# A change to a kernel

A Trainium2 kernel in Tile for eight cores. Each change is traced through the code before it is run; then its result is given, and at the end why.

## The inputs

From the reference program:

~~~python
kernel_name = 'mk_flamingo_gated_d1_seqx_r4_896e5e'
~~~

The reference program's inputs, by name, type and shape, before any split over the cores:

~~~text
x: bfloat16 [32, 256, 256]
ctx_1024: bfloat16 [32, 256, 256]
g_xattn: bfloat16 [1]
g_ffn: bfloat16 [1]
L0_xattn_Wq: bfloat16 [256, 256]
L0_xattn_bq: bfloat16 [256]
L0_xattn_Wk: bfloat16 [256, 256]
L0_xattn_bk: bfloat16 [256]
L0_xattn_Wv: bfloat16 [256, 256]
L0_xattn_bv: bfloat16 [256]
L0_xattn_Wo: bfloat16 [256, 256]
L0_xattn_bo: bfloat16 [256]
L0_ffn_w_gate: bfloat16 [768, 256]
L0_ffn_w_up: bfloat16 [768, 256]
L0_ffn_w_down: bfloat16 [256, 768]
~~~

## The kernel

This version passes the check below.

~~~python
import numpy as np
import ml_dtypes
import concourse.bass as bass
from concourse import mybir
from concourse.kernels.custom_comms.operand import get_peer_info
from concourse.libnrt import PhysicalAddress, logical_to_physical_core_id
F32 = mybir.dt.float32
BF = mybir.dt.bfloat16
I16 = mybir.dt.int16
U16 = mybir.dt.uint16
I8 = mybir.dt.int8
ALU = mybir.AluOpType
ACTF = mybir.ActivationFunctionType
AX = mybir.AxisListType
G8 = [list(range(8))]
W = 178
QMAX = 32767.0
def input_shard_spec():
    c = ("core_a", "core_b", "hbm")
    return {"x": (c, None, None), "ctx_1024": (c, None, None), "L0_ffn_w_gate": (c, None), "L0_ffn_w_up": (c, None), "L0_ffn_w_down": (None, c)}
def _consts():
    bf = ml_dtypes.bfloat16
    p = np.arange(128)
    ident = np.eye(128)
    perm = np.zeros((128, 128))
    perm[p, p ^ 8] = 1.0
    inv = 1.0 / 10000.0 ** (np.arange(0, 16, 2) / 16.0)
    f = np.arange(256)[:, None] * inv[None, :]
    emb = np.concatenate([f, f], -1)
    cos, sin = np.cos(emb).T, np.sin(emb).T
    sin = sin * np.where(np.arange(16) < 8, -1.0, 1.0)[:, None]
    cos, sin = np.tile(cos, (8, 1)), np.tile(sin, (8, 1))
    j = np.arange(W)
    m0 = (np.abs(p[:, None] - j[None]) <= 50)
    m1 = (np.abs(p[:, None] + 50 - j[None]) <= 50)
    mneg = np.where(np.concatenate([m0, m1], 1), 0.0, -240000.0)
    ones = np.zeros((128, 2, 32))
    ones[:, 0, :16] = 1
    ones[:, 1, 16:] = 1
    big = np.concatenate([ident, perm, cos, sin, mneg, ones.reshape(128, 64), m0 * 3.3e38, m1 * 3.3e38], 1).astype(bf)
    me = ((p // 16) % 2 == 0)
    f32 = np.concatenate([ident, np.stack([me, ~me], 1)], 1).astype(np.float32)
    return np.ascontiguousarray(big), np.ascontiguousarray(f32)
def kernel(tc, ins, outs):
    nc = tc.nc
    strict = [0]
    class Ordered:
        def __init__(self, eng):
            self.eng, self.last = eng, None
        def __getattr__(self, k):
            f = getattr(self.eng, k)
            def call(*a, **kw):
                r = f(*a, **kw)
                if strict[0]:
                    if self.last is not None and hasattr(r, "ins"):
                        tc.add_manual_dep(r.ins, self.last.ins.name, mybir.DependencyInfo(mybir.DependencyClass.NoSync, mybir.DependencyReason.DATA), reason="order")
                    if strict[0] == 1:
                        self.last = r
                return r
            return call
    V, S, P, T = Ordered(nc.vector), Ordered(nc.scalar), nc.gpsimd, Ordered(nc.tensor)
    out = outs[0]
    big_np, f32_np = _consts()
    cb_d = nc.inline_tensor(big_np, name="cbig")
    cf_d = nc.inline_tensor(f32_np, name="cf32")
    NB = big_np.shape[1]
    with tc.sbuf_pool(name="c", bufs=1) as cp, tc.sbuf_pool(name="w", bufs=3) as wp, tc.psum_pool(name="ps", bufs=1) as pp:
        n = [0]
        def bigps(dt=F32, cols=1024):
            n[0] += 1
            return pp.tile([128, cols], dt, name=f"b{n[0]}", tag="big", bufs=3)
        def sps(shape, dt=F32):
            n[0] += 1
            return pp.tile(shape, dt, name=f"s{n[0]}", tag="g", bufs=2)
        def after(x, y):
            tc.add_manual_dep(x.ins, y.ins.name, mybir.DependencyInfo(mybir.DependencyClass.NoSync, mybir.DependencyReason.DATA), reason="order")
        table = [None, None]
        def act(o, i, f, **kw):
            r = S.activation(o, i, f, **kw)
            tc.add_manual_dep(r.ins, table[0].ins.name, mybir.DependencyInfo(mybir.DependencyClass.NoSync, mybir.DependencyReason.DATA), reason="act table")
            table[1] = r
            return r
        def load_table(name):
            r = S.preload_act_table_set(name)
            if table[1] is not None:
                tc.add_manual_dep(r.ins, table[1].ins.name, mybir.DependencyInfo(mybir.DependencyClass.NoSync, mybir.DependencyReason.DATA), reason="act table")
            table[0] = r
        g2 = cp.tile([128, 2], BF, name="g2")
        xt = cp.tile([128, 8, 256], BF, name="xt")
        ct = cp.tile([128, 8, 256], BF, name="ct", tag="L2")
        wn = cp.tile([128, 4, 2, 256], BF, name="wn")
        cb = cp.tile([128, NB], BF, name="cb")
        cf = cp.tile([128, 130], F32, name="cf")
        b6 = cp.tile([4, 128], BF, name="b6")
        b2 = cp.tile([2, 128], BF, name="b2")
        bo = cp.tile([128, 256], BF, name="bo")
        wff = cp.tile([128, 704], BF, name="wff")
        def lw(i, k):
            nc.scalar.dma_start(out=wn[:, i], in_=ins["L0_xattn_" + k].rearrange("(c p) f -> p c f", p=128))
        def lx(dst, k, h):
            nc.sync.dma_start(out=dst[:, 4 * h : 4 * h + 4], in_=ins[k][2 * h : 2 * h + 2].rearrange("b (h p) f -> p (b h) f", p=128))
        lx(xt, "x", 0)
        lw(0, "Wk")
        nc.sync.dma_start(out=cb[:, 0:256], in_=cb_d[:, 0:256])
        lw(1, "Wq")
        lx(ct, "ctx_1024", 0)
        for i, k in enumerate(("bk", "bq", "bv")):
            nc.gpsimd.dma_start(out=b6[2 * i : 2 * i + 2, :] if i < 2 else b2[:], in_=ins["L0_xattn_" + k].rearrange("(c p) -> c p", p=128))
        nc.sync.dma_start(out=cb[:, 256:], in_=cb_d[:, 256:])
        lw(2, "Wv")
        nc.sync.dma_start(out=cf[:], in_=cf_d[:, :])
        lx(xt, "x", 1)
        lx(ct, "ctx_1024", 1)
        lw(3, "Wo")
        load_table("natural_log_exp_and_others")
        vp = cp.tile([128, 8, 8, 2, 32], BF, name="vp", tag="L1")
        V.memset(vp[:], 0.0)
        V.memset(wff[96:128, 0:512], 0.0)
        for i, k in enumerate(("g_xattn", "g_ffn")):
            nc.gpsimd.dma_start(out=g2[:, i : i + 1], in_=ins[k][:].partition_broadcast(128))
        nc.gpsimd.dma_start(out=bo[:], in_=ins["L0_xattn_bo"][:].partition_broadcast(128))
        for i, k in enumerate(("w_gate", "w_up")):
            nc.gpsimd.dma_start(out=wff[0:96, i * 256 : i * 256 + 256], in_=ins["L0_ffn_" + k][:, :])
        nc.gpsimd.dma_start(out=wff[:, 512:704].rearrange("p (c f) -> p c f", f=96), in_=ins["L0_ffn_w_down"].rearrange("(c p) f -> p c f", p=128))
        ident, perm = cb[:, 0:128], cb[:, 128:256]
        tab = cb[:, 256:768].rearrange("p (v f) -> p v f", v=2)
        mneg = cb[:, 768 : 768 + 2 * W]
        ones2 = cb[:, 768 + 2 * W : 768 + 2 * W + 64].rearrange("p (a b) -> p a b", a=2)
        mask = cb[:, 832 + 2 * W : 832 + 4 * W]
        identf, me = cf[:, 0:128], cf[:, 128:130]
        onesf = cp.tile([1, 128], F32, name="onesf")
        V.memset(onesf[:], 1.0)
        wT = cp.tile([128, 4, 2, 2, 256], BF, name="wT")
        def wtrans(i, eng):
            nv = 2 if i < 2 else 1
            ps = bigps(BF, 2048)[:, 0 : nv * 512] if nv == 2 else sps([128, 512], BF)[:]
            for v in range(nv):
                for kc in range(2):
                    for oc in range(2):
                        o = v * 512 + kc * 256 + oc * 128
                        T.transpose(ps[:, o : o + 128], wn[:, i, oc, kc * 128 : kc * 128 + 128], perm if v else ident)
            eng(wT[:, i, 0:nv].rearrange("p v k f -> p (v k f)"), ps)
        cT = cp.tile([128, 2, 1024], BF, name="cT", tag="L4")
        xT = cp.tile([128, 2, 1024], BF, name="xT")
        def trans_half(src, dst, h, eng):
            ps = sps([128, 2, 512], BF)
            for kc in range(2):
                for t in range(4):
                    T.transpose(ps[:, kc, t * 128 : t * 128 + 128], src[:, 4 * h + t, kc * 128 : kc * 128 + 128], ident)
            eng(dst[:, :, h * 512 : h * 512 + 512], ps[:])
        half = cp.tile([128, 2], F32, name="half")
        V.memset(half[:], -0.5)
        def ln_tiles(nt):
            n[0] += 1
            return cp.tile([128, nt, 6], F32, name=f"st{n[0]}"), cp.tile([128, nt, 2], F32, name=f"mv{n[0]}"), cp.tile([128, nt], F32, name=f"rs{n[0]}")
        def ln_stats(k, src, t0, tr):
            st, mv, rs = k
            for t in tr:
                V.bn_stats(st[:, t], src[:, t0 + t])
                V.bn_aggr(mv[:, t], st[:, t])
        def ln_rs(k, slow=False):
            st, mv, rs = k
            V.tensor_scalar_add(rs[:], mv[:, :, 1], 1e-5)
            if slow:
                P.tensor_tensor(out=rs[:], in0=rs[:], in1=half[:, 0:2], op=ALU.pow)
            else:
                act(rs[:], rs[:], ACTF.Ln)
                act(rs[:], rs[:], ACTF.Exp, scale=-0.5)
        def ln_out(k, src, dst, t0, tr):
            st, mv, rs = k
            for t in tr:
                V.tensor_scalar(out=dst[:, t0 + t], in0=src[:, t0 + t], scalar1=mv[:, t, 0:1], scalar2=rs[:, t : t + 1], op0=ALU.subtract, op1=ALU.mult)
        def layernorm(src, dst, t0, nt, slow=False):
            k = ln_tiles(nt)
            ln_stats(k, src, t0, range(nt))
            ln_rs(k, slow)
            ln_out(k, src, dst, t0, range(nt))
        xn = cp.tile([128, 8, 256], BF, name="xn", tag="L3")
        strict[0] = 1
        l0, l1 = ln_tiles(4), ln_tiles(4)
        wtrans(0, S.copy)
        ln_stats(l0, xt, 0, range(4))
        ln_rs(l0)
        trans_half(ct, cT, 0, V.tensor_copy)
        bps = sps([128, 4], BF)
        T.transpose(bps[:], b6[:], ident[0:4, 0:4])
        wtrans(1, S.copy)
        bcol = cp.tile([128, 6], BF, name="bcol")
        V.tensor_copy(bcol[:, 0:4], bps[:])
        ln_out(l0, xt, xn, 0, (0,))
        bps2 = sps([128, 8])
        T.matmul(bps2[:, 0:4], lhsT=ident, rhs=bcol[:, 0:4], start=True, stop=True)
        T.matmul(bps2[:, 4:8], lhsT=perm, rhs=bcol[:, 0:4], start=True, stop=True)
        bias = cp.tile([128, 2, 4], F32, name="bias")
        V.tensor_copy(bias[:].rearrange("p a b -> p (a b)"), bps2[:])
        ln_out(l0, xt, xn, 0, (1, 2, 3))
        kqT = cp.tile([128, 2, 2, 1024], BF, name="kqT")
        kT, qT = kqT[:, 0], kqT[:, 1]
        kE = cp.tile([128, 2, 2, 1024], BF, name="kE")
        last_add = [None]
        def qk_mm(i, h, blk, ps=None, vs=(0, 1)):
            src = (cT, xT)[i]
            if ps is None:
                ps = bigps()
            for v in vs:
                for kc in range(2):
                    T.matmul(ps[:, v * 512 : v * 512 + 512], lhsT=wT[:, i, v, kc, blk * 128 : blk * 128 + 128], rhs=src[:, kc, h * 512 : h * 512 + 512], start=kc == 0, stop=kc == 1)
            return ps
        def qk_evac(i, blk, ps):
            n[0] += 1
            tk = wp.tile([128, 2, 2, 2, 256], BF, name=f"tk{n[0]}", tag="A", bufs=3)
            for v in range(2):
                act(tk[:, 1, v], ps[:, v * 512 : v * 512 + 512].rearrange("p (a b) -> p a b", a=2), ACTF.Identity, bias=bias[:, v, i * 2 + blk : i * 2 + blk + 1])
            return tk
        def qk_rope(i, h, blk, tk):
            dst = (kT, qT)[i]
            t, kb = tk[:, 0], tk[:, 1]
            V.tensor_tensor(out=t, in0=kb, in1=tab.unsqueeze(2).to_broadcast([128, 2, 2, 256]), op=ALU.mult)
            qk_sum(i, h, blk, t)
        def qk_sum(i, h, blk, t):
            hs = slice(h * 512, h * 512 + 512)
            d = (kT, qT)[i][:, blk, hs]
            last_add[0] = V.tensor_add(d.rearrange("p (a b) -> p a b", a=2), t[:, 0], t[:, 1])
            if i == 0:
                for par in range(2):
                    (P if h else V).tensor_scalar(out=kE[:, par, blk, hs], in0=d, scalar1=me[:, par : par + 1], scalar2=1.0, op0=ALU.mult, op1=ALU.mult)
        def qk(i, h, blk, on_act):
            ps = qk_mm(i, h, blk)
            qk_rope(i, h, blk, qk_evac(i, blk, ps))
        def vproj(t0):
            ps = sps([128, 2, 256])
            for t in range(2):
                for kc in range(2):
                    T.matmul(ps[:, t], lhsT=cT[:, kc, (t0 + t) * 128 : (t0 + t) * 128 + 128], rhs=wT[:, 2, 0, kc], start=kc == 0, stop=kc == 1)
            p5 = ps[:].rearrange("p t (a b d) -> p t a b d", b=2, d=16)
            for par in range(2):
                V.tensor_copy(vp[:, t0 : t0 + 2, :, par, par * 16 : par * 16 + 16], p5[:, :, :, par])
        oT = cp.tile([128, 2, 1024], BF, name="oT")
        pex = {}
        last_o = [None]
        gd = cp.tile([128, 256], F32, name="gd")
        P.memset(gd[:], 0.0)
        def scores(b, blk):
            for par in range(2):
                tiles = [bigps(), bigps()]
                on_pe = par == 0 or b >= 2
                for rg in range(4 if on_pe else 0):
                    o = (rg % 2) * 512
                    T.matmul(tiles[rg // 2][:, o : o + 2 * W], lhsT=ident, rhs=mneg, start=True, stop=False, skip_group_check=True)
                for kt in range(2):
                    for rg in range(4):
                        o = (rg % 2) * 512 + kt * W
                        T.matmul(
                            tiles[rg // 2][:, o : o + W],
                            lhsT=kE[32 * rg : 32 * rg + 32, par, blk, b * 256 + kt * 128 : b * 256 + kt * 128 + 128],
                            rhs=qT[32 * rg : 32 * rg + 32, blk, b * 256 + kt * 78 : b * 256 + kt * 78 + W],
                            start=not on_pe, stop=kt == 1 or not on_pe, skip_group_check=True,
                        )
                for rp in range(2):
                    n[0] += 1
                    e = wp.tile([128, 1024], BF, name=f"e{n[0]}", tag="E", bufs=10)[:, 0 : 4 * W].rearrange("p (a b) -> p a b", a=2)
                    act(e, tiles[rp][:].rearrange("p (a b) -> p a b", a=2)[:, :, 0 : 2 * W], ACTF.Exp, scale=0.25)
                    if not on_pe:
                        V.tensor_tensor(out=e, in0=e, in1=mask.unsqueeze(1).to_broadcast([128, 2, 2 * W]), op=ALU.min)
                    pex[b, blk, par, rp] = e
        def pvs(b, blk):
            pv = sps([128, 512])
            for par in range(2):
                for kt in range(2):
                    for vd in range(2):
                        for rg in range(4):
                            T.matmul(
                                pv[32 * rg : 32 * rg + 32, vd * 256 + kt * 78 : vd * 256 + kt * 78 + W],
                                lhsT=ones2[:, par] if vd else vp[:, b * 2 + kt, blk * 4 + rg, par],
                                rhs=pex[b, blk, par, rg // 2][:, rg % 2, kt * W : kt * W + W],
                                start=(par == 0 and kt == 0 and vd == 0),
                                stop=(par == 1 and kt == 1 and vd == 1),
                                skip_group_check=True,
                                tile_position=(0, 32 * rg),
                            )
            ln = wp.tile([128, 256], F32, name="ln", bufs=2)
            ri = wp.tile([128, 256], F32, name="ri", bufs=2)
            act(ln[:], pv[:, 256:512], ACTF.Ln)
            act(ri[:], ln[:], ACTF.Exp, scale=-1.0)
            last_o[0] = V.tensor_tensor(out=oT[:, blk, b * 256 : b * 256 + 256], in0=pv[:, 0:256], in1=ri[:], op=ALU.mult)
            P.tensor_tensor(out=ln[:], in0=ln[:], in1=ln[:], op=ALU.mult)
            P.tensor_tensor(out=gd[:], in0=gd[:], in1=ln[:], op=ALU.add)
        xb = cp.tile([128, 8, 256], F32, name="xb")
        tbo = cp.tile([128, 256], F32, name="tbo")
        th = cp.tile([128, 2], F32, name="th")
        x1 = cp.tile([128, 8, 256], F32, name="x1")
        xn2 = cp.tile([128, 8, 256], BF, name="xn2")
        xnT = cp.tile([128, 2, 1024], BF, name="xnT")
        st1 = cp.tile([128, 4], F32, name="st1")
        def oproj_mm(b):
            ps = sps([128, 2, 256])
            for blk in range(2):
                for u in range(2):
                    T.matmul(ps[:, u], lhsT=oT[:, blk, (2 * b + u) * 128 : (2 * b + u) * 128 + 128], rhs=wT[:, 3, 0, blk], start=blk == 0 and u == 0, stop=blk == 1, skip_group_check=True)
            return ps
        def add_x(ps, t, u):
            V.scalar_tensor_tensor(out=x1[:, t + u], in0=ps[:, u], scalar=th[:, 0:1], in1=xb[:, t + u], op0=ALU.mult, op1=ALU.add)
        def oproj(b, slow=False):
            ps = oproj_mm(b)
            for u in range(2):
                add_x(ps, 2 * b, u)
            layernorm(x1, xn2, 2 * b, 2, slow)
        def slow_attention(b, blk):
            fo = oT[:].rearrange("p b f -> p (b f)")
            stage = sqa[:].bitcast(BF)
            ks, qs, vs = stage[:, 0, 0:512].rearrange("p (a f) -> p a f", a=2), stage[:, 0, 512:768], stage[:, 1, 0:512].rearrange("p (t f) -> p t f", t=2)
            S.copy(ks, kE[:].rearrange("p a b f -> p a (b f)")[:, :, bass.ds(blk * 1024 + b * 256, 256)])
            S.copy(qs, qT.rearrange("p b f -> p (b f)")[:, bass.ds(blk * 1024 + b * 256, 256)])
            for kt in range(2):
                S.copy(vs[:, kt], vp[:].rearrange("p t h a f -> p (t h a f)")[:, bass.ds(b * 1024 + blk * 256 + kt * 512, 256)])
            for qt in range(2):
                pv = sps([128, 128])
                for rg in range(4):
                    for par in range(2):
                        r = slice(32 * rg, 32 * rg + 32)
                        ps = sps([128, W])
                        T.matmul(ps[:], lhsT=qs[r, 128 * qt : 128 * qt + 128], rhs=ks[r, par, 78 * qt : 78 * qt + W], start=True, stop=True)
                        n[0] += 1
                        sf = wp.tile([128, 1024], F32, name=f"a{n[0]}", tag="A", bufs=3)
                        ew = wp.tile([128, 1024], BF, name=f"e{n[0]}", tag="E", bufs=10)
                        s = sf[:, 0:W]
                        mx, sm = sf[:, 200:201], sf[:, 201:202]
                        V.scalar_tensor_tensor(out=s, in0=mneg[:, qt * W : qt * W + W], scalar=1e25, in1=ps[:], op0=ALU.mult, op1=ALU.add)
                        V.tensor_reduce(out=mx, in_=s, axis=AX.X, op=ALU.max)
                        S.activation(mx, mx, ACTF.Identity, scale=-0.25)
                        S.activation(s, s, ACTF.Exp, scale=0.25, bias=mx, accum_out=sm)
                        V.reciprocal(sm, sm)
                        P.memset(ew[:, 0:256], 0.0)
                        S.activation(ew[:, 78 * qt : 78 * qt + W], s, ACTF.Identity, scale=sm)
                        pt = bigps(BF, 2048)
                        for kt in range(2):
                            T.transpose(pt[:, kt * 128 : kt * 128 + 128], ew[:, kt * 128 : kt * 128 + 128], ident)
                        S.copy(ew[:, 256:512], pt[:, 0:256])
                        for kt in range(2):
                            T.matmul(
                                pv[r, :],
                                lhsT=vs[:, kt, rg * 64 + par * 32 : rg * 64 + par * 32 + 32],
                                rhs=ew[:, 256 + kt * 128 : 384 + kt * 128],
                                start=(par == 0 and kt == 0),
                                stop=(par == 1 and kt == 1),
                                skip_group_check=True,
                                tile_position=(0, 32 * rg),
                            )
                S.copy(fo[:, bass.ds(blk * 1024 + b * 256 + qt * 128, 128)], pv[:])
        def xmax(b):
            V.tensor_reduce(out=st1[:, b : b + 1], in_=xn2[:, 2 * b : 2 * b + 2].rearrange("p a b -> p (a b)"), axis=AX.X, op=ALU.max, apply_absolute_value=True)
        def xtrans(b, stat=True):
            t = 2 * b
            if stat:
                xmax(b)
            ps = sps([128, 2, 256], BF)
            for u in range(2):
                for kc in range(2):
                    T.transpose(ps[:, kc, u * 128 : u * 128 + 128], xn2[:, t + u, kc * 128 : kc * 128 + 128], ident)
            S.copy(xnT[:, :, b * 256 : b * 256 + 256], ps[:])
        def warm(dm, k):
            for _ in range(k):
                T.matmul(dm[:, 0:512], lhsT=ident, rhs=cb[:, 0:512], start=True, stop=True)
        pk0 = qk_mm(0, 0, 0)
        ek0 = qk_evac(0, 0, pk0)
        ln_stats(l1, xt, 4, (0, 1))
        trans_half(xn, xT, 0, V.tensor_copy)
        pk1 = qk_mm(0, 0, 1, vs=(0,))
        qk_rope(0, 0, 0, ek0)
        pq0 = qk_mm(1, 0, 0)
        qk_mm(0, 0, 1, pk1, (1,))
        wtrans(2, V.tensor_copy)
        eq0 = qk_evac(1, 0, pq0)
        ek1 = qk_evac(0, 1, pk1)
        qk_rope(1, 0, 0, eq0)
        qk_rope(0, 0, 1, ek1)
        pq1 = qk_mm(1, 0, 1)
        eq1 = qk_evac(1, 1, pq1)
        strict[0] = 2
        qk_rope(1, 0, 1, eq1)
        scores(0, 0)
        vproj(0)
        ln_stats(l1, xt, 4, (2, 3))
        ln_rs(l1)
        ln_out(l1, xt, xn, 4, range(4))
        trans_half(ct, cT, 1, V.tensor_copy)
        scores(0, 1)
        vproj(2)
        e2 = cp.tile([128, 2], F32, name="e2")
        r = V.tensor_scalar(out=e2[:], in0=g2[:], scalar1=2.0, scalar2=60.0, op0=ALU.mult, op1=ALU.min)
        tc.add_manual_dep(r.ins, last_add[0].ins.name, mybir.DependencyInfo(mybir.DependencyClass.NoSync, mybir.DependencyReason.DATA), reason="order")
        act(e2[:], e2[:], ACTF.Exp)
        V.tensor_scalar_add(e2[:], e2[:], 1.0)
        V.reciprocal(e2[:], e2[:])
        V.tensor_scalar(out=th[:], in0=e2[:], scalar1=-2.0, scalar2=1.0, op0=ALU.mult, op1=ALU.add)
        pvs(0, 0)
        trans_half(xn, xT, 1, V.tensor_copy)
        qk(0, 1, 0, True)
        scores(1, 0)
        pvs(0, 1)
        wtrans(3, V.tensor_copy)
        bps = sps([128, 2], BF)
        T.transpose(bps[:], b2[:], ident[0:2, 0:2])
        V.tensor_copy(bcol[:, 4:6], bps[:])
        ps = sps([128, 256])
        for kc in range(2):
            T.matmul(ps[:], lhsT=bcol[:, 4 + kc : 5 + kc].to_broadcast([128, 128]), rhs=wT[:, 3, 0, kc], start=kc == 0, stop=kc == 1)
        V.tensor_tensor(out=tbo[:], in0=ps[:], in1=bo[:], op=ALU.add)
        V.tensor_scalar(out=tbo[:], in0=tbo[:], scalar1=th[:, 0:1], scalar2=None, op0=ALU.mult)
        def residual(b):
            P.tensor_tensor(out=xb[:, 2 * b : 2 * b + 2], in0=xt[:, 2 * b : 2 * b + 2], in1=tbo[:].unsqueeze(1).to_broadcast([128, 2, 256]), op=ALU.add)
        residual(0)
        qk(1, 1, 0, True)
        qk(0, 1, 1, True)
        scores(1, 1)
        residual(1)
        pvs(1, 0)
        qk(1, 1, 1, True)
        oproj(0)
        vproj(4)
        scores(2, 0)
        pvs(1, 1)
        residual(2)
        residual(3)
        xtrans(0)
        oproj(1)
        sblk = cp.tile([128, 22], F32, name="sblk")
        sinv = cp.tile([128, 22], F32, name="sinv")
        wq8 = cp.tile([128, 22, 32], I8, name="wq8")
        wdq = cp.tile([128, 704], BF, name="wdq")
        w3 = wff[:].rearrange("p (b k) -> p b k", k=32)
        first = V.tensor_reduce(out=sblk[:], in_=w3, axis=AX.X, op=ALU.max, apply_absolute_value=True)
        V.tensor_scalar(out=sblk[:], in0=sblk[:], scalar1=1.0 / 7.0, scalar2=1e-12, op0=ALU.mult, op1=ALU.max)
        V.reciprocal(sinv[:], sblk[:])
        V.tensor_tensor(out=wq8[:], in0=w3, in1=sinv[:].unsqueeze(2).to_broadcast([128, 22, 32]), op=ALU.mult)
        V.tensor_tensor(out=wdq[:].rearrange("p (b k) -> p b k", k=32), in0=wq8[:], in1=sblk[:].unsqueeze(2).to_broadcast([128, 22, 32]), op=ALU.mult)
        tc.add_manual_dep(first.ins, last_add[0].ins.name, mybir.DependencyInfo(mybir.DependencyClass.NoSync, mybir.DependencyReason.DATA), reason="order")
        vproj(6)
        scores(2, 1)
        pvs(2, 0)
        xtrans(1)
        scores(3, 0)
        pvs(2, 1)
        sgu_w = cp.tile([128, 4, 96], BF, name="sgu_w")
        sd_w = cp.tile([16, 1536], BF, name="sd_w")
        wgu = cp.tile([128, 4, 8, 96], BF, name="wgu")
        wdT = cp.tile([128, 6, 256], BF, name="wdT")
        def send_gu():
            ps = sps([128, 4, 96], BF)
            for i in range(4):
                T.transpose(ps[:, i], wdq[0:96, i * 128 : i * 128 + 128], ident[0:96, 0:96])
            V.tensor_copy(sgu_w[:], ps[:])
            with tc.collective(replica_groups=G8, shared_outs=[wgu[:]], sems=1) as cc:
                inc = cc.remote_dma_broadcast_einops(wgu[:], sgu_w[:], remote_sem=cc.sems[0], repeat="R p a f -> S p a R f")
                cc.wait_inc(cc.sems[0], inc, acquire=[wgu[:]])
        def send_down():
            for hf in range(2):
                ps = bigps(BF, 2048)[0:16, 0:768]
                for c in range(3):
                    for oc in range(2):
                        o = 512 + oc * 96
                        T.transpose(ps[:, c * 256 + oc * 128 : c * 256 + oc * 128 + 128], wdq[:, o : o + 96].rearrange("p (j c) -> p c j", c=6)[:, 3 * hf + c], ident)
                S.copy(sd_w[:, hf * 768 : hf * 768 + 768], ps)
            wd2 = wdT[:].rearrange("p c f -> p (c f)")
            with tc.collective(replica_groups=G8, shared_outs=[wd2], sems=1) as cc:
                inc = cc.remote_dma_broadcast_einops(wd2, sd_w[:], remote_sem=cc.sems[0], repeat="R j f -> S (R j) f")
                cc.wait_inc(cc.sems[0], inc, acquire=[wd2])
        oproj(2)
        scores(3, 1)
        send_gu()
        pvs(3, 0)
        pvs(3, 1)
        strict[0] = 1
        dm = bigps()
        ps = oproj_mm(3)
        kl = ln_tiles(2)
        for u in range(2):
            add_x(ps, 6, u)
        for u in range(2):
            V.bn_stats(kl[0][:, u], x1[:, 6 + u])
        for u in range(2):
            V.bn_aggr(kl[1][:, u], kl[0][:, u])
        xtrans(2, False)
        ln_rs(kl)
        xmax(2)
        warm(dm, 7)
        load_table("exp_and_others")
        for u in range(2):
            V.tensor_scalar(out=xn2[:, 6 + u], in0=x1[:, 6 + u], scalar1=kl[1][:, u, 0:1], scalar2=kl[2][:, u : u + 1], op0=ALU.subtract, op1=ALU.mult)
        xmax(3)
        xtrans(3, False)
        def gsend(loc, k):
            nm = f"gm{n[0]}"
            n[0] += 1
            ev = cp.tile([128, 8, k], F32, name=nm + "e")
            lm = cp.tile([128, k], F32, name=nm + "l")
            with tc.collective(replica_groups=G8, shared_outs=[ev[:]], sems=1) as cc:
                (recv,) = cc.sems
                inc = cc.remote_dma_broadcast_einops(ev[:], loc[:], remote_sem=recv, repeat="R p f -> S p R f")
                cc.wait_inc(recv, inc, acquire=[ev[:]])
            return nm, ev, lm, k
        def gfinish(g, fill=None):
            nm, ev, lm, k = g
            n[0] += 1
            V.tensor_reduce(out=lm[:], in_=ev[:].rearrange("p r k -> p k r"), axis=AX.X, op=ALU.max)
            row = cp.tile([128, k], F32, name=f"{nm}r{n[0]}")
            ps = sps([128, k, 128])
            for i in range(k):
                T.matmul(ps[:, i], lhsT=lm[:, i : i + 1].to_broadcast([128, 128]), rhs=identf, start=True, stop=True)
            if fill is not None:
                fill()
            V.tensor_reduce(out=row[:], in_=ps[:], axis=AX.X, op=ALU.max)
            return row
        tiny = {}
        def sc(nm, dt=F32, k=1):
            if nm not in tiny:
                tiny[nm] = cp.tile([128, k], dt, name=nm)
            return tiny[nm]
        def ts(o, i, s1, s2, op0, op1):
            return V.tensor_scalar(out=o[:], in0=i, scalar1=s1, scalar2=s2, op0=op0, op1=op1)
        def scratch(dt=BF):
            n[0] += 1
            return wp.tile([128, 1024], dt, name=f"e{n[0]}", tag="E", bufs=10)
        def rowmax(src, acc, op=ALU.max):
            ab = scratch()
            return V.tensor_scalar(out=ab[:], in0=src, scalar1=1.0, scalar2=None, op0=ALU.mult, op1=op, accum_out=acc)
        def absval(src):
            ab = scratch()
            V.tensor_scalar(out=ab[:].bitcast(U16), in0=src.bitcast(U16), scalar1=0x7FFF, scalar2=None, op0=ALU.bitwise_and)
            return ab
        def accmax(ab, acc):
            V.tensor_scalar(out=ab[:], in0=ab[:], scalar1=1.0, scalar2=None, op0=ALU.mult, op1=ALU.max, accum_out=acc)
        def absmax(src, acc):
            accmax(absval(src), acc)
        def redmax(st, nm):
            l = sc(nm)
            V.tensor_reduce(out=l[:], in_=st, axis=AX.X, op=ALU.max)
            return l
        xi = cp.tile([128, 2, 1024], I16, name="xi", tag="L2")
        xq = cp.tile([128, 2, 1024], BF, name="xq", tag="L4")
        lx1 = sc("lx1")
        def quant_x(between=False):
            V.tensor_reduce(out=lx1[:], in_=st1[:], axis=AX.X, op=ALU.max)
            g_x = gsend(lx1, 1)
            if between:
                send_down()
                warm(dm, 3)
            gx = gfinish(g_x)
            if between:
                warm(dm, 3)
                strict[0] = 0
            sx, isx = sc("sx"), sc("isx")
            ts(sx, gx[:, 0:1], 1.0 / QMAX, 1e-12, ALU.mult, ALU.max)
            V.reciprocal(isx[:], sx[:])
            prev = None
            for h in range(2):
                hs = slice(h * 512, h * 512 + 512)
                r = V.tensor_scalar(out=xi[:, :, hs], in0=xnT[:, :, hs], scalar1=isx[:], scalar2=None, op0=ALU.mult)
                if prev is not None:
                    after(r, prev)
                prev = V.tensor_copy(xq[:, :, hs], xi[:, :, hs])
        gb = cp.tile([128, 2, 6, 1024], BF, name="gb", tag="L5")
        gq = gb[:, 0].bitcast(I16)
        uq = gb[:, 1].bitcast(I16)
        stm = [cp.tile([128, 6], F32, name=f"stm{i}") for i in range(4)]
        sqa = cp.tile([128, 4, 1024], U16, name="sqa", tag="L7")
        hb = cp.tile([128, 6, 1024], BF, name="hb", tag="L6")
        pb = hb
        hq = hb[:].bitcast(I16)
        def project(i, c):
            ps = bigps()
            for kc in range(2):
                for h in range(2):
                    T.matmul(ps[:, h * 512 : h * 512 + 512], lhsT=wgu[:, i * 2 + kc].rearrange("p r f -> p (r f)").rearrange("p (m c) -> p c m", c=6)[:, c], rhs=xq[:, kc, h * 512 : h * 512 + 512], start=kc == 0, stop=kc == 1)
            S.copy(gb[:, i, c], ps[:])
        ucl = [None]
        def scales(g, nm):
            s, inv, c = sc(nm + "s"), sc(nm + "i"), sc(nm + "c")
            ts(s, g, sc("sx")[:], 1.0 / QMAX, ALU.mult, ALU.mult)
            ts(s, s[:], 1e-12, None, ALU.max, ALU.bypass)
            V.reciprocal(inv[:], s[:])
            ucl[0] = ts(c, inv[:], sc("sx")[:], None, ALU.mult, ALU.bypass)
            return s, c
        def ha_scale(g):
            sh, ish, ch, fh = sc("sh"), sc("ish"), sc("ch"), sc("fh")
            ts(sh, g[:], fh[:], 1.0 / QMAX, ALU.mult, ALU.mult)
            ts(sh, sh[:], 1e-12, None, ALU.max, ALU.bypass)
            V.reciprocal(ish[:], sh[:])
            V.tensor_tensor(out=ch[:], in0=fh[:], in1=ish[:], op=ALU.mult)
        def bigmax(src, acc, absolute=True, op=ALU.max):
            V.tensor_reduce(out=acc, in_=src.rearrange("p c f -> p (c f)"), axis=AX.X, op=op, apply_absolute_value=absolute)
        def gate_stats(slow=False):
            st2 = sc("st2", k=2)
            if slow:
                bigmax(gb[:, 0], st2[:, 0:1], False)
                bigmax(gb[:, 0], st2[:, 1:2], False, ALU.min)
            else:
                V.tensor_reduce(out=st2[:, 0:1], in_=stm[0][:], axis=AX.X, op=ALU.max)
                V.tensor_reduce(out=st2[:, 1:2], in_=stm[2][:], axis=AX.X, op=ALU.min)
            V.tensor_scalar(out=st2[:, 1:2], in0=st2[:, 1:2], scalar1=-1.0, scalar2=None, op0=ALU.mult)
            return gsend(st2, 2)
        gg = [None]
        def gate_scales(g_g, fill=None):
            gmx = sc("gmx")
            gm2 = gg[0] = gfinish(g_g, fill)
            V.tensor_tensor(out=gmx[:], in0=gm2[:, 0:1], in1=gm2[:, 1:2], op=ALU.max)
            sg, cg = scales(gmx[:], "g")
            ts(sc("hsg"), sg[:], 0.5, None, ALU.mult, ALU.bypass)
            ts(sc("fh"), sg[:], 1.0 / 65536.0, None, ALU.mult, ALU.bypass)
        def sigmoid_q(c, hold=None):
            tt = wp.tile([128, 1024], F32, name=f"a{n[0]}", tag="A", bufs=3)
            n[0] += 1
            act(tt[:], gq[:, c], ACTF.Tanh, scale=sc("hsg")[:])
            sq = scratch(U16)[:] if hold is None else hold
            P.tensor_scalar(out=sq, in0=tt[:], scalar1=32768.0, scalar2=32768.0, op0=ALU.mult, op1=ALU.add)
            return sq
        def gquant(c):
            return V.tensor_scalar(out=gq[:, c], in0=gb[:, 0, c], scalar1=sc("gc")[:], scalar2=None, op0=ALU.mult)
        quant_x(True)
        for c in range(6):
            project(0, c)
            rowmax(gb[:, 0, c], stm[0][:, c : c + 1])
            rowmax(gb[:, 0, c], stm[2][:, c : c + 1], ALU.min)
        strict[0] = 1
        g_g = gate_stats()
        ua = {}
        def uabs(c):
            ua[c] = absval(gb[:, 1, c])
        def umax(c):
            accmax(ua[c], stm[1][:, c : c + 1])
        for c in range(5):
            project(1, c)
        uabs(0)
        umax(0)
        def fill():
            project(1, 5)
            uabs(1)
        gate_scales(g_g, fill)
        qp, tp, sp_, hp, df, dd = sc("qp", I16), sc("tp"), sc("sp_", U16), sc("hp"), sc("df"), sc("dd")
        gquant(0)
        ts(qp, gg[0][:, 0:1], sc("gc")[:], None, ALU.mult, ALU.bypass)
        act(tp[:], qp[:], ACTF.Tanh, scale=sc("hsg")[:])
        pre = {0: sigmoid_q(0, sqa[:, 0])}
        gquant(1)
        pre[1] = sigmoid_q(1, sqa[:, 1])
        gquant(2)
        pre[2] = sigmoid_q(2, sqa[:, 2])
        umax(1)
        uabs(2)
        ts(sp_, tp[:], 32768.0, 32768.0, ALU.mult, ALU.add)
        uabs(3)
        V.tensor_tensor(out=hp[:], in0=qp[:], in1=sp_[:], op=ALU.mult)
        gquant(3)
        pre[3] = sigmoid_q(3, sqa[:, 3])
        umax(2)
        ha_scale(hp)
        umax(3)
        gquant(4)
        pre[4] = sigmoid_q(4)
        uabs(4)
        umax(4)
        gquant(5)
        pre[5] = sigmoid_q(5)
        uabs(5)
        umax(5)
        l4 = sc("l4k", k=2)
        V.tensor_reduce(out=l4[:, 1:2], in_=gd[:], axis=AX.X, op=ALU.max)
        V.tensor_reduce(out=l4[:, 0:1], in_=stm[1][:], axis=AX.X, op=ALU.max)
        g_u = gsend(l4, 2)
        gcs = {}
        for c in range(2, 6):
            gcs[c] = scratch()
            act(gcs[c][:], gq[:, c], ACTF.Identity, scale=sc("ch")[:])
        def hraw(c):
            V.tensor_tensor(out=hb[:, c], in0=gq[:, c], in1=pre[c], op=ALU.mult)
        def hquant(c):
            if c < 2:
                V.tensor_scalar(out=hq[:, c], in0=hb[:, c], scalar1=sc("ch")[:], scalar2=None, op0=ALU.mult)
            else:
                V.tensor_tensor(out=hq[:, c], in0=gcs[c][:], in1=pre[c], op=ALU.mult)
        def uquant(c):
            if c in (1, 4):
                act(uq[:, c], gb[:, 1, c], ACTF.Identity, scale=cu[:])
            else:
                P.tensor_scalar(out=uq[:, c], in0=gb[:, 1, c], scalar1=cu[:], scalar2=1.0, op0=ALU.mult, op1=ALU.mult)
        def product(c):
            V.tensor_tensor(out=pb[:, c], in0=hq[:, c], in1=uq[:, c], op=ALU.mult)
        def pabs(c):
            ab = scratch()
            if c in (2, 3):
                V.tensor_scalar(out=ab[:].bitcast(U16), in0=pb[:, c].bitcast(U16), scalar1=0x7FFF, scalar2=None, op0=ALU.bitwise_and)
            else:
                act(ab[:], pb[:, c], ACTF.Abs)
            pa[c] = ab
        def pmax(c):
            accmax(pa[c], stm[3][:, c : c + 1])
        pa = {}
        dm2 = bigps()
        def warm_p(c, k):
            for _ in range(k):
                T.matmul(dm2[:, 0:512], lhsT=ident, rhs=pb[:, c, 0:512], start=True, stop=True)
        hraw(0)
        def fill():
            hraw(1)
            hquant(0)
        gu = gfinish(g_u, fill)
        su, cu = scales(gu[:, 0:1], "u")
        flag = cp.tile([1, 1], mybir.dt.int32, name="flag")
        fs = sc("fs")
        for c in (1, 4, 0, 2, 5, 3):
            uquant(c)
        hquant(1)
        for c in (2, 4, 5, 3):
            hquant(c)
        for o, i, s1, s2, op0, op1 in (
            (df, sc("gs")[:], 0.25, 0.279, ALU.mult, ALU.add),
            (fs, gu[:, 1:2], 5625.0, 2.0, ALU.is_gt, ALU.mult),
            (dd, hp[:], sc("fh")[:], df[:], ALU.mult, ALU.subtract),
            (dd, dd[:], 0.0, 1.0, ALU.is_lt, ALU.mult),
        ):
            P.tensor_scalar(out=o[:], in0=i, scalar1=s1, scalar2=s2, op0=op0, op1=op1)
        P.tensor_tensor(out=fs[:], in0=dd[:], in1=fs[:], op=ALU.add)
        P.tensor_scalar(out=flag[:], in0=fs[0:1, :], scalar1=1.0, scalar2=0.0, op0=ALU.mult, op1=ALU.add)
        for c in (1, 0, 4):
            product(c)
            pabs(c)
            warm_p(c, 3)
        pmax(1)
        product(2)
        pabs(2)
        warm_p(2, 3)
        pmax(0)
        product(5)
        pabs(5)
        warm_p(5, 3)
        product(3)
        pabs(3)
        warm_p(3, 6)
        for c in (4, 2, 3, 5):
            pmax(c)
            for _ in range(2):
                T.matmul(dm2[:, 0:512], lhsT=ident, rhs=pa[c][:, 0:512], start=True, stop=True)
        g_p = gsend(redmax(stm[3][:], "l5"), 1)
        strict[0] = 0
        pid = nc.partition_id(engines=[mybir.EngineType.SP, mybir.EngineType.Activation])
        fv = nc.values_load(flag[0:1, 0:1], min_val=0, max_val=3)
        with tc.If(fv > 0):
            with tc.If(fv > 1):
                with tc.For_i(0, 4) as b:
                    with tc.For_i(0, 2) as blk:
                        slow_attention(b, blk)
                for b in range(4):
                    oproj(b, True)
                    xtrans(b)
                quant_x()
                for c in range(6):
                    project(0, c)
                gate_scales(gate_stats(True))
                for c in range(6):
                    project(1, c)
                bigmax(gb[:, 1], stm[1][:, 0:1])
                gu2 = gsend(stm[1][:, 0:1], 1)
                V.tensor_scalar(out=gq[:], in0=gb[:, 0], scalar1=sc("gc")[:], scalar2=None, op0=ALU.mult)
                scales(gfinish(gu2)[:], "u")
                for c in range(6):
                    uquant(c)
            for c in range(6):
                sq = sigmoid_q(c, sqa[:, c] if c < 4 else None)
                V.tensor_tensor(out=hb[:, c], in0=gq[:, c], in1=sq, op=ALU.mult)
            bigmax(hb[:], stm[2][:, 0:1])
            ha_scale(gfinish(gsend(stm[2][:, 0:1], 1)))
            V.tensor_scalar(out=hq[:], in0=hb[:], scalar1=sc("ch")[:], scalar2=None, op0=ALU.mult)
            V.tensor_tensor(out=pb[:], in0=hq[:], in1=uq[:], op=ALU.mult)
            bigmax(pb[:], stm[3][:, 0:1])
            g_p2 = gsend(stm[3][:, 0:1], 1)
            V.tensor_copy(g_p[1][:], g_p2[1][:])
        for e in (V, S, T):
            e.last = None
        strict[0] = 1
        dm3 = bigps()
        gp = gfinish(g_p, lambda: warm(dm3, 8))
        strict[0] = 0
        fp, so, iso, co, to = sc("fp"), sc("so"), sc("iso"), sc("co"), sc("to")
        V.tensor_tensor(out=fp[:], in0=sc("sh")[:], in1=su[:], op=ALU.mult)
        ts(so, gp[:], fp[:], 1.0 / QMAX, ALU.mult, ALU.mult)
        ts(so, so[:], 1e-12, None, ALU.max, ALU.bypass)
        V.reciprocal(iso[:], so[:])
        V.tensor_tensor(out=co[:], in0=fp[:], in1=iso[:], op=ALU.mult)
        V.tensor_tensor(out=to[:], in0=so[:], in1=th[:, 1:2], op=ALU.mult)
        oi = hb[:].bitcast(I16)
        oq = cp.tile([128, 6, 1024], BF, name="oq", tag="L1")
        res = cp.tile([128, 8, 256], BF, name="res", tag="L3")
        every = cp.tile([128, 16384], BF, name="every", tag="L5")
        pieces = ((0, 1), (1, 1), (2, 2), (4, 2), (6, 2))
        def landing(u, nu):
            return every[:, u * 2048 : (u + nu) * 2048].rearrange("p (r h f) -> p r h f", r=8, h=nu)
        def fquant(u, nu):
            hs = slice(u * 128, (u + nu) * 128)
            if nu == 1:
                V.tensor_scalar(out=oi[:, :, hs], in0=pb[:, :, hs], scalar1=co[:], scalar2=None, op0=ALU.mult)
                V.tensor_copy(oq[:, :, hs], oi[:, :, hs])
                return
            for c in (0, 3):
                V.tensor_scalar(out=oi[:, c : c + 3, hs], in0=pb[:, c : c + 3, hs], scalar1=co[:], scalar2=None, op0=ALU.mult)
            S.copy(oq[:, 0:3, hs], oi[:, 0:3, hs])
            V.tensor_copy(oq[:, 3:6, hs], oi[:, 3:6, hs])
        def down(u):
            ps = sps([128, 256])
            for i, c in enumerate((3, 4, 5, 0, 1, 2)):
                T.matmul(ps[:], lhsT=oq[:, c, u * 128 : u * 128 + 128], rhs=wdT[:, c], start=i == 0, stop=i == 5)
            V.scalar_tensor_tensor(out=res[:, u], in0=ps[:], scalar=to[:], in1=x1[:, u], op0=ALU.mult, op1=ALU.add)
        strict[0] = 1
        fquant(0, 1)
        fquant(1, 1)
        down(0)
        fquant(2, 2)
        down(1)
        strict[0] = 0
        down(2)
        down(3)
        for u in (4, 6):
            fquant(u, 2)
            down(u)
            down(u + 1)
        with tc.collective(replica_groups=G8, shared_outs=[every[:]], sems=5) as cc:
            for arm in tc.SwitchCoreId([mybir.EngineType.Pool], n=256):
                rank = arm.logical % 8
                phys = [PhysicalAddress.from_phys(logical_to_physical_core_id(arm.logical - rank + r, arm.node_id_4), node_id=arm.node_id_4) for r in range(8)]
                if rank:
                    info = get_peer_info(phys[rank], phys[0])
                    for i, (u, nu) in enumerate(pieces):
                        cc.remote_dma(landing(u, nu)[:, rank], res[:, u : u + nu], remote_sem=cc.sems[i], pid=info.peer_pid, routing_id=info.peer_routing_id, dma_engine_mask=info.peer_dma_mask)
                else:
                    cc.wait_entry_barrier(synchronizes=[every[:]])
                    total = sum(get_peer_info(phys[r], phys[0]).peer_dma_mask.bit_count() for r in range(1, 8))
                    for i, (u, nu) in enumerate(pieces):
                        cc.wait_inc(cc.sems[i], total, acquire=[landing(u, nu)])
        with tc.If(pid == 0):
            for u, nu in pieces:
                nc.scalar.dma_start(out=out[u // 2].rearrange("(h p) f -> p h f", p=128)[:, u % 2 : u % 2 + nu], in_=res[:, u : u + nu])
            for u, nu in pieces:
                for h in range(nu):
                    k = u + h
                    nc.sync.dma_start(out=out[:, :, :].rearrange("(r t) (h p) f -> t h p r f", t=4, p=128)[k // 2, k % 2, :, 1:8], in_=landing(u, nu)[:, 1:8, h])
~~~

## The check

Each version is built for the chip and then run in the instruction-level simulator with its race detector on. The run must end, and the outputs must be finite and agree with the reference within bounds. A version can fail by a data race, a semaphore race, a deadlock, NaN or inf, wrong values, a read of memory that it has not written, or a refusal by the build. The simulator fills memory that was never written with NaN and refuses most reads of bytes that still belong to an earlier tile. Tile gives a tile its slot at its first write; tiles of one tag take their slots in the order in which the code first writes them, while other ready work may be reordered; a deadlock over slots is found when the kernel is built.

## Change 1, to the kernel above

~~~diff
--- before.py
+++ after.py
@@ -695,10 +695,6 @@
         def pmax(c):
             accmax(pa[c], stm[3][:, c : c + 1])
         pa = {}
-        dm2 = bigps()
-        def warm_p(c, k):
-            for _ in range(k):
-                T.matmul(dm2[:, 0:512], lhsT=ident, rhs=pb[:, c, 0:512], start=True, stop=True)
         hraw(0)
         def fill():
             hraw(1)
@@ -724,22 +720,16 @@
         for c in (1, 0, 4):
             product(c)
             pabs(c)
-            warm_p(c, 3)
         pmax(1)
         product(2)
         pabs(2)
-        warm_p(2, 3)
         pmax(0)
         product(5)
         pabs(5)
-        warm_p(5, 3)
         product(3)
         pabs(3)
-        warm_p(3, 6)
         for c in (4, 2, 3, 5):
             pmax(c)
-            for _ in range(2):
-                T.matmul(dm2[:, 0:512], lhsT=ident, rhs=pa[c][:, 0:512], start=True, stop=True)
         g_p = gsend(redmax(stm[3][:], "l5"), 1)
         strict[0] = 0
         pid = nc.partition_id(engines=[mybir.EngineType.SP, mybir.EngineType.Activation])
@@ -778,7 +768,10 @@
             e.last = None
         strict[0] = 1
         dm3 = bigps()
-        gp = gfinish(g_p, lambda: warm(dm3, 8))
+        for src, k in [(pb[:, c], 3) for c in (1, 0, 4, 2, 5, 3)] + [(pa[c], 2) for c in (4, 2, 3, 5)]:
+            for _ in range(k):
+                T.matmul(dm3[:, 0:512], lhsT=ident, rhs=src[:, 0:512], start=True, stop=True)
+        gp = gfinish(g_p, lambda: warm(dm3, 6))
         strict[0] = 0
         fp, so, iso, co, to = sc("fp"), sc("so"), sc("iso"), sc("co"), sc("to")
         V.tensor_tensor(out=fp[:], in0=sc("sh")[:], in1=su[:], op=ALU.mult)
@@ -815,13 +808,14 @@
         down(0)
         fquant(2, 2)
         down(1)
-        strict[0] = 0
+        strict[0] = 2
         down(2)
         down(3)
         for u in (4, 6):
             fquant(u, 2)
             down(u)
             down(u + 1)
+        strict[0] = 0
         with tc.collective(replica_groups=G8, shared_outs=[every[:]], sems=5) as cc:
             for arm in tc.SwitchCoreId([mybir.EngineType.Pool], n=256):
                 rank = arm.logical % 8
~~~

### Trace

1. The hunks in order.
- Hunk 1 removes `dm2 = bigps()` (PSUM tag "big", bufs=3) and the helper `warm_p`.
- Hunk 2 removes the `warm_p` calls and the matmuls over `pa[c]` from the product section. Those read `pb` (tag "L6") and `pa` (tag "E", bufs=10).
- Hunk 3, after the `tc.If`, adds 18 matmuls over `pb[:, c]` and 8 over `pa[c]`, all into `dm3[:, 0:512]`. The fill of `gfinish` drops from 8 to 6 warm matmuls.
- Hunk 4 puts `down(2)` through `down(7)` and `fquant(4,2)`, `fquant(6,2)` under `strict[0] = 2` instead of 0, and restores 0 before the collective.

2. Hunk 1: does any use of `dm2` or `warm_p` remain? The uses were `warm_p(c, 3)`, `warm_p(2, 3)`, `warm_p(5, 3)`, `warm_p(3, 6)` and the loop after `pmax(c)`; all are removed. No reader of `dm2` existed, and no explicit wait goes with the block. `pa = {}` stays. PSUM stays at three "big" tiles of 4096 bytes, six banks, plus two banks for tag "g". The removal closes.

3. Hunk 2: on V, `accmax(pa[c], ...)` writes `pa[c]` in place and the removed matmuls read the result. With them gone, V runs `pmax(4)`, `pmax(2)`, `pmax(3)`, `pmax(5)` and then `redmax`. T has nothing in this stretch after the matmuls of `gfinish(g_u, fill)`. V's chain needs nothing from T here, so the chain stands.

4. Hunk 3, operands. `src[:, 0:512]` on `pb[:, c]` is [128, 512] BF, and on the tile `pa[c]` the same. `lhsT=ident` is [128,128] BF in SBUF. The output is 512 fp32, 2 KiB, the first bank of `dm3`. The Trainium skill's page on PSUM gives one bank as the limit of a matmul output, so it fits. Every matmul has `start=True, stop=True`, so each overwrites and nothing accumulates. The dict holds keys 1, 0, 4, 2, 5, 3, so `pa[4]`, `pa[2]`, `pa[3]`, `pa[5]` exist. The loop rebinds `src` and `k` in the kernel's scope. The functions that use these names take them as parameters or assign them locally (`rowmax(src, acc)`, `gsend(loc, k)`, `src = (cT, xT)[i]`), and later loops bind `k` again before use.

5. Contents of `pb`. On the fast path `product(c)` wrote all six blocks before the If. On the slow path `hb[:, c]` is written, then `hq`, then `V.tensor_tensor(out=pb[:], ...)`. Either way the bytes are finite BF products when the If ends. The next writer is `fquant(0, 1)`, which writes `oi = hb[:].bitcast(I16)` over the same tile. Could it overwrite under the matmuls? Both accesses go to the tile `hb`, in code order read then write, and the framework derives that WAR wait from the tile's access history. `fquant` on V then waits for PE. PE at that point needs `ident`, `pb` and `pa`, and then `lm` and `identf` for the `gfinish` matmuls; `lm` is V's earlier reduce. No cycle forms.

6. Contents of `pa`. The four tiles are now read after the If, on T behind the matmuls over `pb`, which the If writes, so their "E" slots stay occupied throughout it. Does code in the If take "E" slots? Yes: `slow_attention` makes `ew` tiles, and `sigmoid_q(c, sqa[:, c] if c < 4 else None)` makes two by `scratch()` for c = 4 and 5.

7. Counting "E" slots at entry to the If. In order the last tiles are `pre[4]`, `ua[4]`, `pre[5]`, `ua[5]`, `gcs[2..5]`, `pa[1]`, `pa[0]`, `pa[4]`, `pa[2]`, `pa[5]`, `pa[3]`.
- `ua` ends with `umax`.
- `gcs[c]`, `pre[4]` and `pre[5]` end with `hquant(c)`; the If builds its own `sq` and does not use them.
- `pa[1]` and `pa[0]` end with `pmax(1)` and `pmax(0)`.
So four slots are held and six are free.

8. Demand inside the If. One body of `slow_attention` has 2 (qt) × 4 (rg) × 2 (par) = 16 `ew` tiles. First trip: `ew` is written by `P.memset`, used by the Identity activation, the transposes, the copy and the two matmuls into `pv`, then has no further user. A middle trip (qt=0, rg=3, par=1) is the eighth tile: six free slots serve it once earlier ones are released. The last trip is the sixteenth and acts the same. One slot would suffice for progress. The later two scratch tiles are consumed by `V.tensor_tensor(out=hb[:, c], ...)`. The question is whether a seventh tile must take the slot of a held `pa`. A strict ring of ten would give the four `gcs` slots, then those of `pa[1]` and `pa[0]`, then that of `pa[4]`, whose reader stands after the If: a deadlock at build. The allocator is described as taking slots from a free pool when they are released, not as a ring, so the seventh tile takes any released slot. Under that rule the count closes with six slots in hand. This is the point on which the pass rests most.

9. Stale-data side of the same point. Since the readers after the If are accessors of `pa[c]`, its release comes after them; no `ew` may land on those bytes. On the slow path `pa` holds values from the fast path's product, finite BF numbers, and the results go only to `dm3`, which nothing reads. Values of the output are unaffected.

10. `dm3`'s slot. `dm3` gets its slot at the first new matmul, after the If. Other "big" tiles by then include `dm`, last written in `quant_x(True)`; the `project` tiles, evacuated by `S.copy(gb[:, i, c], ps[:])`; `pt` in `slow_attention`, evacuated by `S.copy`. Three slots can be free. The `gfinish` output `ps` is in tag "g", another bank, so V's read of `ps` while PE warms `dm3` meets no shared bank.

11. The order under `strict[0] = 1`. `e.last = None` for V, S and T precedes it, so the first new matmul gets no edge back across the If. T's order is 26 new matmuls, one `gfinish` matmul (k = 1), six warm matmuls. V's second reduce needs only the `gfinish` matmul. No edge points backwards.

12. Hunk 4. With `strict[0]` at 2 each V, S, T call gets a NoSync edge to `self.last`, and `last` stays at the final strict-1 instruction. For T that is the last matmul of `down(1)`, for V its `scalar_tensor_tensor`, for S the copy in `fquant(2, 2)`. First trip: `down(2)` on T goes after `down(1)`'s matmuls. Middle: `fquant(4, 2)` on V goes after `down(1)`'s add, which waits on T's earlier matmuls only. Last: `down(7)` has the same anchor. Every anchor precedes its follower in code, so no loop arises. Tag "g" with two slots still rotates through `down`'s matmul-then-add. Data edges such as `oq` to matmul remain semaphores from the framework, so the NoSync edges replace none. `strict[0] = 0` returns before the collective.

13. Weighing. Operands, banks, WAR on `hb` and the ordering edges close. The riskiest new access is the read of `pa[c]` after the If, which holds four of ten "E" slots across a body that first-writes eighteen more tiles; the six free slots and the last use of `ew` in the `pv` matmul close it under free-pool allocation. Should slots rotate strictly, a build-time deadlock would come first. The forecast is a pass, with that as the residual doubt.

Verdict before the run: it passes the check (chance of passing: 71 in 100).

### Result

The version deadlocked.

~~~text
concourse.bass_interp.DeadlockException: Deadlock detected!
Tile e183_1523 (needed by I-1489, BassTileConditionalBlock from kernel.py::737) is waiting for a slot of tag 'E' of pool 'w' (bufs=10); only 4 of that tag's slots are held (by e176_1446, e177_1450, e178_1454, e179_1457), but this control-flow block can't start until as many are free as its body uses.
If the tiles on a line above must be live at the same time, raise bufs= for their tag or give some of them another tag.
Core 0, ins I-2083, InstMatmult from kernel.py::53 deadlocked waiting for instruction I-2073, InstTensorTensor from kernel.py::53 to complete in instruction I-2083
Core 0, ins I-2083, InstMatmult from kernel.py::53 deadlocked waiting for instruction I-2037, InstTensorTensor from kernel.py::53 to complete in instruction I-2083
Core 0, ins I-2085, InstMatmult from kernel.py::53 deadlocked waiting for instruction I-2084, Inst
~~~

## Trying a fix

The message says that the conditional block I-1489 cannot start until as many slots of tag 'E' are free as its body uses, and that four stay held. Counting `n[0]`, e176 to e179 are `pa[4]`, `pa[2]`, `pa[5]`, `pa[3]`, and e183 is the first `ew` of `slow_attention`. Hunk 3 reads those four `pa` tiles after the `tc.If`, on T behind the matmuls over `pb`, which the block writes, so their releases stand behind the block. The body writes 16 `ew` tiles and two scratch tiles; it likely claims all ten slots, and only six are free. Block and readers wait on each other. Steps 7 and 8 counted four and six, but assumed tile-by-tile claims. The late warming matmuls need an operand outside tag 'E'. `pb`, in tag "L6", serves: position, destination and count of matmuls stay as the change set them.

~~~diff
--- before.py
+++ after.py
@@ -769,5 +769,5 @@
         strict[0] = 1
         dm3 = bigps()
-        for src, k in [(pb[:, c], 3) for c in (1, 0, 4, 2, 5, 3)] + [(pa[c], 2) for c in (4, 2, 3, 5)]:
+        for src, k in [(pb[:, c], 3) for c in (1, 0, 4, 2, 5, 3)] + [(pb[:, c], 2) for c in (4, 2, 3, 5)]:
             for _ in range(k):
                 T.matmul(dm3[:, 0:512], lhsT=ident, rhs=src[:, 0:512], start=True, stop=True)
~~~

With `pmax` as the last user of every `pa` tile, all ten 'E' slots can be free before the conditional block. The new reads of `pb` need no further slot, and `fquant(0, 1)` already has to wait for such reads. `dm3` takes a "big" slot only after the block. The residual risk is a second fault in the anchors of hunk 4, which the build stopped too early to show; they point backwards only. Chance of passing: 88 in 100.

The patched version passed the check.

The run confirms that removing the eight late matmuls over the four `pa` tiles is enough; it does not show how many slots the block asks for, and the patched version was not run on a chip. The patch cures the fault for the check: no "E" tile has a reader behind the block. It gives up the late reads of `pa`, the only part of the change taken back. Placing those reads before the If would also release the slots. Hunk 4 passed only together with the rest, so no run tested it alone.

## Why change 1 failed

The deciding rule comes from the message: a control-flow block needs its slots free before it starts. The message gives no figure for the demand. The passing kernel enters a block with the same body and at most ten slots free, and six were too few here, so the demand lies between seven and ten. In the passing kernel the matmuls over `pa[c]` stood before the If, so all "E" slots could be released by then.

On a chip. The build stops while the instructions are being ordered, so no program exists and nothing reaches a chip.

The trace in hindsight. Step 8 went wrong: "One slot would suffice for progress" and "the count closes with six slots in hand". An If is scheduled as one discrete unit, so its demand must be free at entry. Eighteen tiles cannot itself be the demand, since the passing kernel has the same body and only ten slots. Capped at `bufs=10` and compared with the six free at the line `with tc.If(fv > 0)`, the count would have shown the probable shortage.

Step 7 rightly found four held slots and six free. Step 8 did name a build-time deadlock, but tied it to a strict ring, which is not the mechanism in the message. Step 13 carried that false alternative into the forecast, and its claim that the six free slots close the access repeats the error of step 8.

To carry over. When a change moves a tile's last reader past a Tile If whose body uses none of that tag's tiles held at entry, count the slots of that tag still held at the If against what the body needs, up to `bufs`, as the block needs them free before it starts.
